# A change to a kernel

A Trainium2 kernel in raw Bass. Each change is traced through the code before it is run; then its result is given, and at the end why.

## The inputs

From the reference program:

~~~python
kernel_name = 'mk_sandwich_d1_jaxref_r8_e8cfbd'
_drawn_inputs = setup_inputs
def setup_inputs(seed: int=0):
    np.random.seed(seed)
    _w = jnp.asarray
    def _L0_attn_setup():
        import jax, jax.numpy as jnp
        import numpy as np
        NUM_HEADS = 16
        key = jax.random.key(seed)
        ks = jax.random.split(key, 11)
        B, S, D = (4, 128, 128)
        M = 128
        hd = D // NUM_HEADS
        s = 0.02
        return {'x': jax.random.normal(ks[0], (B, S, D), jnp.float32), 'Wq': jax.random.normal(ks[1], (D, D), jnp.float32) * s, 'bq': jax.random.normal(ks[2], (D,), jnp.float32) * s, 'Wk': jax.random.normal(ks[3], (D, D), jnp.float32) * s, 'bk': jax.random.normal(ks[4], (D,), jnp.float32) * s, 'Wv': jax.random.normal(ks[5], (D, D), jnp.float32) * s, 'bv': jax.random.normal(ks[6], (D,), jnp.float32) * s, 'Wo': jax.random.normal(ks[7], (D, D), jnp.float32) * s, 'bo': jax.random.normal(ks[8], (D,), jnp.float32) * s, 'rel_k': jax.random.normal(ks[9], (2 * M + 1, hd), jnp.float32), 'rel_v': jax.random.normal(ks[10], (2 * M + 1, hd), jnp.float32)}
    _L0_attn_in = _L0_attn_setup()
    def _L0_ffn_setup():
        import jax, jax.numpy as jnp
        import numpy as np
        E = 16
        H = 128
        F = 256
        TOP_K = 1
        B, S = (2, 128)
        key = jax.random.key(seed)
        ks = jax.random.split(key, 7)
        s = 0.02
        return {'hidden_states': jax.random.normal(ks[0], (B, S, H), jnp.float32), 'w_router': jax.random.normal(ks[1], (E, H), jnp.float32) * s, 'gate_up_proj': jax.random.normal(ks[2], (E, H, 2 * F), jnp.float32) * s, 'down_proj': jax.random.normal(ks[3], (E, F, H), jnp.float32) * s, 'w_gate': jax.random.normal(ks[4], (F, H), jnp.float32) * s, 'w_up': jax.random.normal(ks[5], (F, H), jnp.float32) * s, 'w_down': jax.random.normal(ks[6], (H, F), jnp.float32) * s}
    _L0_ffn_in = _L0_ffn_setup()
    _d = {'L0_attn_x': _L0_attn_in['x'], 'L0_attn_Wq': _L0_attn_in['Wq'], 'L0_attn_bq': _L0_attn_in['bq'], 'L0_attn_Wk': _L0_attn_in['Wk'], 'L0_attn_bk': _L0_attn_in['bk'], 'L0_attn_Wv': _L0_attn_in['Wv'], 'L0_attn_bv': _L0_attn_in['bv'], 'L0_attn_Wo': _L0_attn_in['Wo'], 'L0_attn_bo': _L0_attn_in['bo'], 'L0_attn_rel_k': _L0_attn_in['rel_k'], 'L0_attn_rel_v': _L0_attn_in['rel_v'], 'L0_ffn_w_router': _L0_ffn_in['w_router'], 'L0_ffn_gate_up_proj': _L0_ffn_in['gate_up_proj'], 'L0_ffn_down_proj': _L0_ffn_in['down_proj'], 'L0_ffn_w_gate': _L0_ffn_in['w_gate'], 'L0_ffn_w_up': _L0_ffn_in['w_up'], 'L0_ffn_w_down': _L0_ffn_in['w_down']}
    _x0 = _d['L0_attn_x']
    _d['L0_attn_x'] = jax.random.normal(jax.random.fold_in(jax.random.key(seed), 1), (16, 512, 128), dtype=_x0.dtype)
    del _x0
    return _d
def setup_inputs(seed=0):
    import zlib
    import numpy as np
    out = dict(_drawn_inputs(seed))
    spreads = {}
    factors = {'L0_attn_bq': 3.688, 'L0_attn_Wk': 4.338, 'L0_attn_bk': 8.0}
    for name, (base, spread) in spreads.items():
        noise = np.random.default_rng([zlib.crc32(name.encode()), seed]).standard_normal(out[name].shape)
        drawn = base * np.exp(spread * noise) if base else spread * noise
        out[name] = jnp.asarray(drawn.astype(out[name].dtype))
    for name, factor in factors.items():
        out[name] = (out[name] * factor).astype(out[name].dtype)
    return out
~~~

## The kernel

This version passes the check below. Parts that the changes do not touch are left out, as marked.

~~~python
from contextlib import ExitStack
import math
import concourse.bass as bass
import numpy as np
from concourse import mybir
F32 = mybir.dt.float32
F16 = mybir.dt.float16
I32 = mybir.dt.int32
U32 = mybir.dt.uint32
ACT = mybir.ActivationFunctionType
ALU = mybir.AluOpType
AX = mybir.AxisListType
B, S, D = 16, 512, 128
H, HD = 16, 8
M = 128
NP = B // 2
P = 128
NT = S // P
E, F = 16, 256
# ... lines 20 to 25 left out
TERMS = ((0, 0), (0, 1), (1, 0))
# ... lines 27 to 53 left out
WHOLE_ARRAY = (slice(0, P),)
COLUMN_TILES = tuple(slice(32 * c, 32 * c + 32) for c in range(4))
def attention(nc, out, x, Wq, bq, Wk, bk, Wv, bv, Wo, bo, rel_k, rel_v, w_router, gate_up, down, w_gate, w_up, w_down):
# ... lines 57 to 60 left out
    qt_d = dram("qt_d", [B * H, ROWS_HEAD, S], F16)
    qm_d = dram("qm_d", [B * H, HD, NU, len(TERMS), S], F16)
    qn_d = dram("qn_d", [B * P, NE8 * NT * 16], F16)
    kt_d = dram("kt_d", [B * H, ROWS_TERM, NT, 2, P], F16)
# ... lines 65 to 92 left out
def newton_step(eng, k, root, half, tmp, c15):
# ... lines 94 to 97 left out
    if k % 4 == 2:
        return eng.tensor_tensor(tmp[:], c15[:], tmp[:], ALU.subtract)
    return eng.tensor_tensor(root[:], root[:], tmp[:], ALU.mult)
def attention_phase(nc, ctx, a):
# ... lines 102 to 113 left out
    def part_of_shared(start, *shape):
        n = math.prod(shape)
        assert start + n <= shared_part.shape[1]
# ... lines 117 to 119 left out
    wqT, wkT, wvT, woT = (sb(n, [P, P]) for n in ("wqT", "wkT", "wvT", "woT"))
# ... lines 121 to 126 left out
    Wt = sb("Wt", [ROWS_REL, WT_W + 1], F16)
    Wn = sb("Wn", [P, WN_W + 1], F16)
    hmask = sb("hmask", [P, H])
    shared_part = sb("shared_part", [P, 4 * 1024 + 2 * 2048 + 2 * 2048 + 4 * 576 + Z_W * HD])
    part16 = shared_part[:].bitcast(F16)
    KC = [part16[0:ROWS_CON, 2048 * j:2048 * j + 2048].rearrange("p (b g v k) -> p b g v k", b=2, g=4, v=2) for j in range(NT)]
    QC = [part16[0:ROWS_CON, 8192 + 4096 * r:12288 + 4096 * r].rearrange("p (b g h q) -> p b g h q", b=2, g=4, h=4) for r in range(2)]
    QT = [part16[0:ROWS_REL, 16384 + 4096 * r:20480 + 4096 * r].rearrange("p (b h q) -> p b h q", b=2, h=H) for r in range(2)]
    VC = [shared_part[:, 12288 + 576 * j:12864 + 576 * j].rearrange("p (b v h n) -> p b v h n", b=2, v=2, h=H) for j in range(NT)]
# ... lines 136 to 140 left out
    we16 = we32.bitcast(F16)
    n16 = NE8 * H * 32
    Qb = [we16[:, n16 * r:n16 * (r + 1)].rearrange("p (e h q) -> p e h q", e=NE8, h=H) for r in range(2)]
    Qn = [we16[:, n16 * (2 + r):n16 * (3 + r)].rearrange("p (e h k) -> p e h k", e=NE8, h=H) for r in range(2)]
    kn = [we16[:, 4 * n16 + KN_W * r:4 * n16 + KN_W * (r + 1)] for r in range(2)]
    at = (4 * n16 + 2 * KN_W) // 2
    xt = [we32[:, at + S * r:at + S * (r + 1)].rearrange("p (t d) -> p t d", t=NT) for r in range(2)]
    qf = we32[:, at + 2 * S:at + 3 * S]
    kf = we32[:, at + 3 * S:at + 5 * S].rearrange("p (v k) -> p v k", v=2)
    assert at + 5 * S <= E * (2 * F + 2 * D)
    st = sb("st", [P, NT, 6])
    mv = sb("mv", [P, NT, 2])
    var = sb("var", [P, NT])
# ... lines 154 to 159 stand in the diff
    qm = ks[:].rearrange("p a t v k -> p (a t v k)")
    zrow = sb("zrow", [P, ROW])
    number_i = sb("number_i", [P, NT], I32)
    number = sb("number", [P, NT])
    vst = sb("vst", [P, NT, 2, H, 9])
    mx = sb("mx", [P, NT * 16])
    ms = sb("ms", [P, 2, NT * 16], F16)
    oA, oB, oS = (sb(n, [P, S]) for n in ("oA", "oB", "oS"))
    xr = sb("xr", [P, NT, D])
    y = sb("y", [P, NT, D])
    st2 = sb("st2", [P, NT, 6])
# ... lines 171 to 180 left out
    oh = sb("oh", [P, NT, E], F16)
    tri16 = sb("tri16", [P, P], F16)
    ones16 = sb("ones16", [P, P], F16)
# ... lines 184 to 205 left out
    sc = [pb(f"sc{r}", [P, S]) for r in range(2)]
    mix = [pb(f"mix{r}", [P, S]) for r in range(2)]
# ... lines 208 to 223 left out
    pad = sb("pad", [P, GROUP])
    st3 = [sb(f"st3{r}", [P, GROUP, 6]) for r in range(2)]
    mv3 = [sb(f"mv3{r}", [P, GROUP, 2]) for r in range(2)]
    var3, rstd3 = ([sb(f"{n}{r}", [P, GROUP]) for r in range(2)] for n in ("var3_", "rstd3_"))
    rtmp3 = sb("rtmp3", [P, GROUP])
    oidx_f = [sb(f"oidx_f{r}", [P, GROUP]) for r in range(OUT_RING)]
    oidx = [sb(f"oidx{r}", [P, GROUP], U32) for r in range(OUT_RING)]
    gu = [full[:].rearrange("p (c n) -> p c n", c=4) for full in (*sc, rel[1])]
    tr = [mix[r][:, 0:P] for r in range(2)]
    y_p = [pv[0][:, 0:D], pv[1][:, 0:D], rel[0][:, 0:D]]
    m = a["moe_sem"]
# ... lines 235 to 241 stand in the diff
             "dve_passed pool_passed sp_passed root root2 top_step sg_done number_step sg_step xs_done oh_rdy cnt_ps cnt_read al_step spot_rdy z_st "
             "x2T_st unit_ld0 unit_ld1 unit_ld2 unit_ld3 unit_gu unit_tick unit_silu unit_hid unit_dn unit_out unit_st0 unit_st1 unit_st2 unit_st3")
    s = {n: sem(n) for n in names.split()}
    x_ld = [s["x_ld0"], s["x_ld1"]]
    qn_ld = [s["qn_ld0"], s["qn_ld1"]]
    qc_ld = [s["qc_ld0"], s["qc_ld1"]]
    kc_ld = [s[f"kc_ld{j}"] for j in range(NT)]
    unit_ld = [s[f"unit_ld{r}"] for r in range(4)]
    unit_st = [s[f"unit_st{r}"] for r in range(4)]
    def by_tile(x, t):
        return x[:, P * t:P * t + P].rearrange("p (e g b) -> p e g b", e=NE8, g=GROUPS_T)
    def in_order(x, t):
        return x[:, P * t:P * t + P].rearrange("p (g e b) -> p e g b", e=NE8, g=GROUPS_T)
    def at_least(eng, name, value):
        if not (isinstance(value, int) and value <= 0):
            eng.wait_ge(s[name] if isinstance(name, str) else name, value)
# ... lines 258 to 263 left out
    for slot in range(SLOTS):
        shared.append(("row max", slot))
        for half in range(2):
            if slot - 64 * half in PREPARE_PE:
                shared.append(("prepare", half, PREPARE_PE[slot - 64 * half]))
        for half in range(2):
            if slot - FINISH[half] in FINISH_PE[half]:
                shared.append(("finish", half, FINISH_PE[half][slot - FINISH[half]]))
    assert len(shared) % 2 == 0
    place = {job: n for n, job in enumerate(shared)}
    def bank(*job):
        return mix[place[job] % 2]
# ... lines 276 to 280 left out
    def wait_for_bank(pe, job, i, prev, nxt, nxt2):
        n, turns_back = place[job] - 2, 0
        while True:
            if n < 0:
                if isinstance(i, int) and i == 0:
                    return
                n, turns_back = n + len(shared), 1
                nxt, nxt2 = True, nxt
                prev = not isinstance(i, int) or i > 1
            what, turn = shared[n], i - turns_back
            if what[0] == "row max" and nxt:
                pe.wait_ge(s["mx_done"], 128 * (turn + 1) + what[1] + 1)
# ... lines 293 to 298 stand in the diff
                c = 2 * turn - what[1]
                pe.wait_ge(*((s["ln_step"], 8 * c + 1), (s["x2T_ev"], c + 1), (s["lg_read"], c + 1), (s["cnt_read"], c + 1))[what[2]])
                return
            n -= 2
    wraw = [w_flat[0][:, 0:S * 4][:, P * n:P * n + P] for n in range(4)]
    wg_raw = w_flat[0][:, S * 4:S * 8]
    wr_raw = wg_raw[0:E, 6 * P:7 * P]
    gu_raw = [wg_raw[:, P * n:P * n + P] for n in range(6)]
    rkT = w_flat[1][0:HD, 0:S * 4][:, 0:2 * M + 1]
    rpad = w_flat[1][0:HD, 0:S * 4][:, 512:1024]
    tri = w_flat[1][:, S * 4:S * 8][:, 1024:1024 + P]
    rzero = w_flat[1][0:HD, 0:S * 4][:, 1024:1024 + P]
    rpart = [w_flat[1][0:HD, 0:S * 4][:, 1280 + 256 * n:1536 + 256 * n].bitcast(F16) for n in range(2)]
# ... lines 312 to 329 left out
    def _(sp):
        def load_x(n, b2):
            at_least(sp, "xn_done", 2 * n + b2 - 1)
            sp.dma_start(xt[b2][:], x[bass.ds(2 * n + b2, 1)].rearrange("o (t p) d -> p (o t) d", p=P)).then_inc(x_ld[b2], 16)
        load_x(0, 0)
        with nc.allow_non_contiguous_dma(reason="small tables, once"):
            ld = s["w_ld"]
            for n, W in enumerate((Wq, Wk)):
# ... lines 338 to 345 left out
            for n, W in enumerate((Wv, Wo)):
# ... lines 347 to 364 left out
        def load_wt():
            for u in range(NU):
                for t, (_, kp) in enumerate(TERMS):
                    r = u * len(TERMS) + t
                    c = OFF0 - WT_0 - u
                    sp.dma_start(Wt[r:ROWS_REL:NU * len(TERMS), 0:WT_W], rpart[kp][:, c:c + WT_W]).then_inc(s["wt_ld"], 16)
# ... lines 371 to 381 left out
        def store_qn(n, b2):
            c = 2 * n + b2
            sp.wait_ge(s["qsplit"], 3 * c + 2)
            sp.dma_start(qn_d[bass.ds(c * P, P)], qp[b2][:].rearrange("p e t b -> p (e t b)")).then_inc(s["qn_st"], 16)
        def store_q(n, b2):
            c = 2 * n + b2
            sp.wait_ge(s["qsplit"], 3 * c + 3)
            for tm, (qpart, _) in enumerate(TERMS):
# ... lines 390 to 400 left out
        def store_kv(n, b2):
            c = 2 * n + b2
            sp.wait_ge(s["ksplit"], 2 * c + 2)
            for tm, (_, kpart) in enumerate(TERMS):
                sp.dma_start(kt_d[bass.ds(c * H, H), HD * tm:HD * tm + HD].rearrange("h d t v k -> h d (t v k)"),
                             ks[:, kpart].rearrange("p t v k -> p (t v k)")).then_inc(s["ks_st"], 16)
            sp.wait_ge(s["v_ev"], c + 1)
# ... lines 408 to 479 left out
        def load_experts():
            sp.wait_ge(s["nat_ps"], 128 * NP)
            sp.wait_ge(s["ksplit"], 2 * B)
            sp.wait_ge(s["qsplit"], 3 * B)
            sp.wait_ge(s["k_ev"], B)
            sp.wait_ge(s["xn_done"], B)
# ... lines 486 to 552 left out
        sp.wait_ge(s["dve_set"], RPART_READY)
# ... lines 554 to 622 left out
            load_ysh(g)
        for g in range(2):
            load_x1(g)
        for g in range(2, GROUPS):
            load_ysh(g)
            if g + 1 < GROUPS:
                load_rows(g + 1)
            if g > 2:
                load_x1(g - 1)
        load_x1(GROUPS - 1)
    @block.tensor
    def _(pe):
# ... lines 635 to 640 stand in the diff
                pe.wait_ge(s["xn_done"], c + 1)
                for t in range(NT):
# ... lines 643 to 652 stand in the diff
                mm.then_inc(s["v_ps"], 1)
        pe.wait_ge(s["pool_set"], POOL_SET_DONE)
        pe.wait_ge(s["dve_set"], BOUNDS)
        transpose(mix[1][0:8, 0:P], bnd[:]).then_inc(s["bnd_ps"], 1)
        pe.wait_ge(s["act_zero"], ACT_ZEROES)
        pe.wait_ge(s["w_ld"], 16 * LOADS)
        for a in range(2):
            mm = transpose(rel[1][0:HD, M * a:M * a + M], rk_rows[:, a, :])
        mm.then_inc(s["rk_ps"], 1)
        prep(0, 0, 0, mix[0])
        pe.wait_ge(s["dve_set"], BOUNDS + 2)
        nc.tensor.matmul(mix[1][:, P:P + 8], ones[0:8, :], bnd8[:], start=True, stop=True).then_inc(s["bnd_ps"], 1)
        pe.wait_ge(s["dve_set"], SCALED)
        for n in range(2):
            mm = transpose(sc[0][:, P * n:P * n + P], wraw[n])
        mm.then_inc(s["pe_set"], 1)
        pe.wait_ge(s["w_ld2"], 16 * MORE_LOADS)
# ... lines 670 to 676 stand in the diff
        prep(0, 0, 3, mix[1])
        def late_weights():
            pe.wait_ge(s["w_ld3"], 16 * LATE_LOADS)
            pe.wait_ge(s["dve_set"], RPART_READY)
            for n in range(4):
                transpose(rel[0][:, P * n:P * n + P], gu_raw[n])
            for n in range(2):
                transpose(rel[1][:, P * n:P * n + P], gu_raw[4 + n])
            transpose(rel[1][:, 2 * P:2 * P + E], wr_raw).then_inc(s["pe_set"], 1)
        def natural(n, b2, k, nat, tiled):
            c = 2 * n + b2
            if k == 0:
                pe.wait_ge(s["k_ev"], c + 1)
# ... lines 690 to 699 left out
            parts = COLUMN_TILES if tiled else WHOLE_ARRAY
            for rows in parts:
                nc.tensor.matmul(nat[rows, :], lq[:, rows], kn[b2][:, at:at + S], start=True, stop=False, skip_group_check=True)
            for rows in parts:
                mm = nc.tensor.matmul(nat[rows, near], le[:, rows], Wn[:, x0:x0 + last - first], start=False, stop=True, skip_group_check=True)
            mm.then_inc(s["nat_ps"], 1)
        def scores(i, slot):
# ... lines 707 to 713 left out
            bank = sc[slot % 2]
            qc = QC[t % 2][:, b2]
            if not near:
                for keys in COLUMN_TILES:
                    mm = nc.tensor.matmul(bank[keys, :], KC[j][:, b2, q8, 1, keys], qc[:, q8], start=True, stop=True, skip_group_check=True)
            if near:
                view = bank[:].rearrange("p (h b u) -> p h b u", h=H, u=NU)
# ... lines 721 to 724 left out
                for g in range(4):
                    mm = nc.tensor.matmul(bank[:, P * g:P * g + P], KC[j][:, b2, g, 0, :], qc[:, g, :, 32 * q8:32 * q8 + 32],
                                          start=False, stop=(g == 3), skip_group_check=True)
            mm.then_inc(s["s_done"], 1)
        def values(i, tile, k):
# ... lines 730 to 741 left out
            for g in range(4):
                h = 4 * g + hh
                mm = nc.tensor.matmul(pv[b2][32 * g:32 * g + 9, P * hh:P * hh + P], VC[j][:, b2, 0 if near else 1, h, :],
                                      wt[:, :, b2, h, :],
                                      start=(j == 0 and hh == 0), stop=(j == NT - 1), skip_group_check=True)
            if near:
                for q32 in range(NS):
                    z0 = Z_0 + P * (j - t) - query_of(NB * q32 + k) - (NU - 1)
                    lv = Rv[:, z0:z0 + NU, :].rearrange("p u d -> p (u d)")
                    mm = nc.tensor.matmul(rel[k // 4][32 * q32:32 * q32 + 32, P * (k % 4):P * (k % 4) + P], lv,
                                          wt[:, q32, :, :, NU * k:NU * k + NU], start=(j == max(0, t - 1) and k % 4 == 0),
                                          stop=(j == min(NT - 1, t + 1)), skip_group_check=True)
            mm.then_inc(s["pv_done"], 1)
        def finish(n, b2, step, mix):
            c = 2 * n + b2
            if step == 0:
                pe.wait_ge(s["O_rdy"], c + 1)
                for t in range(NT):
                    mm = nc.tensor.matmul(mix[:, P * t:P * t + P], oB[:, P * t:P * t + P], woT[:], start=True, stop=True)
                mm.then_inc(s["op_ps"], 1)
            elif step == 1:
                pe.wait_ge(s["xn2_done"], c + 1)
                for t in range(NT):
                    mm = transpose(mix[:, P * t:P * t + P], xs[:, t, 0:D])
                mm.then_inc(s["x2T_ps"], 1)
# ... lines 767 to 771 left out
            else:
                pe.wait_ge(s["x2T_ev"], c + 1)
                for t in range(NT):
                    mm = nc.tensor.matmul(mix[:, E * t:E * t + E], x2T[:, P * t:P * t + P], wrT[:], start=True, stop=True)
                mm.then_inc(s["lg_ps"], 1)
        def turn(i, prev, nxt, nxt2):
            for slot in range(SLOTS):
                scores(i, slot)
                if nxt:
                    wait_for_bank(pe, ("row max", slot), i, prev, nxt, nxt2)
                    natural(i + 1, slot // 64, slot % 64, bank("row max", slot), abs(slot // 32 - slot // 8 % 4) > 1)
                for half in range(2):
                    if (nxt2 if half else nxt) and slot - 64 * half in PREPARE_PE:
                        job = ("prepare", half, PREPARE_PE[slot - 64 * half])
                        wait_for_bank(pe, job, i, prev, nxt, nxt2)
                        prep(i + 1 + half, 1 - half, job[2], bank(*job))
# ... lines 788 to 794 left out
                for half in range(2):
                    finish_at = (FINISH_PE if nxt else LAST_FINISH_PE)[half]
                    if (prev or half == 0) and slot - FINISH[half] in finish_at:
                        job = ("finish", half, finish_at[slot - FINISH[half]])
                        wait_for_bank(pe, job, i, prev, nxt, nxt2)
                        finish(i - half, half, job[2], bank(*job))
        def prologue(n, b2, step, mix):
            c = 2 * n + b2
            if step == 2:
                pe.wait_ge(s["q_ev"], c + 1)
            if step == 3:
                pe.wait_ge(s["k_read"], c + 1)
            prep(n, b2, step, mix)
        pe.wait_ge(s["sp_set"], 16 * NE8 // 2)
        pe.wait_ge(s["wn_ld"], 16 * NE8 // 2)
        pe.wait_ge(s["q_ev"], 1)
        pe.wait_ge(s["k_read"], 1)
        pe.wait_ge(s["v_ev"], 1)
        for k in range(128):
# ... lines 814 to 816 left out
            natural(0, k // 64, k % 64, (*mix, *sc)[k % 4], False)
# ... lines 818 to 822 left out
        pe.wait_ge(s["v_ev"], 3)
        pe.wait_ge(s["rv_ld"], 16 * RV_PARTS)
        pe.wait_ge(s["wt_ld"], 16 * NU * len(TERMS))
        pe.wait_ge(s["act_set"], 3)
# ... lines 827 to 829 left out
        def gates_and_ups(u):
            pe.wait_ge(unit_ld[u % 4], 16 * (u // 4 + 1))
            for c in range(2):
# ... lines 833 to 836 left out
                nc.tensor.matmul(sc[c][:], sgu[:, P * c:P * c + P], unit_x[u % 4], start=True, stop=True).then_inc(s["unit_tick"], 1)
                nc.tensor.matmul(pv[c][:], sgu[:, F + P * c:F + P * c + P], unit_x[u % 4], start=True, stop=True).then_inc(s["unit_gu"], 1)
        def downs(u):
# ... lines 840 to 843 left out
            for t in range(NT):
                for c in range(2):
                    mm = nc.tensor.matmul(rel[u % 2][:, P * t:P * t + P], unit_h[u % 2][:, c, P * t:P * t + P], sdn[:, c, :],
                                          start=(c == 0), stop=(c == 1), skip_group_check=True)
                if t % 2 == 0:
                    mm.then_inc(s["unit_tick"], 1)
            mm.then_inc(s["unit_dn"], 1)
# ... lines 851 to 885 left out
        def expert_gates(n):
# ... lines 887 to 893 left out
            for c in range(4):
                mm = nc.tensor.matmul(gu[n % 3][:, c, :], we[n % RING][:, P * c:P * c + P], sT[n % 4], start=True, stop=True)
            mm.then_inc(m["gu_ps"], 1)
        def expert_downs(n):
            pe.wait_ge(m["h_done"], n + 1)
            at_least(pe, m["y_ev"], n - 2)
            for c in range(2):
                mm = nc.tensor.matmul(y_p[n % 3], hT[n % 4][:, c, :], we[n % RING][:, 2 * F + D * c:2 * F + D * c + D], start=(c == 0), stop=(c == 1))
            mm.then_inc(m["y_ps"], 1)
        for n in range(SORTED):
            if n < SORTED - 2:
                transpose_rows(n + 2)
            expert_gates(n)
            if n >= 2:
                expert_downs(n - 2)
        for n in (SORTED - 2, SORTED - 1):
            expert_downs(n)
    @block.scalar
    def _(act):
        def prep(n, b2, step, mix):
# ... lines 914 to 919 stand in the diff
                act.wait_ge(s["q_ps"], c + 1)
                at_least(act, "qsplit", 3 * c)
                nc.scalar.activation(qf[:], mix[:], ACT.Identity, bias=bq_s[:, 0:1]).then_inc(s["q_ev"], 1)
            elif step == 2:
                act.wait_ge(s["k_ps"], c + 1)
                at_least(act, "ksplit", 2 * c)
                nc.scalar.activation(kf[:, 0, :], mix[:], ACT.Identity, bias=kb[:, 0:1]).then_inc(s["k_read"], 1)
            elif step == 3:
                act.wait_ge(s["k_read"], c + 1)
                at_least(act, "nat_ps", 64 * (c - 1))
                nc.scalar.copy(kn[b2][:, PLAIN_AT:LEFT_AT], kf[:, 0, :])
            elif step == 4:
                nc.scalar.activation(kn[b2][:, LEFT_AT:KN_W], kf[:, 0, 0:EDGE], ACT.Identity, bias=kb[:, 1:2])
            elif step == 5:
                nc.scalar.activation(kn[b2][:, 0:EDGE], kf[:, 0, S - EDGE:S], ACT.Identity, bias=kb[:, 2:3])
            else:
                nc.scalar.activation(kf[:, 1, 0:S // 2], kf[:, 0, 0:S // 2], ACT.Identity, bias=kb[:, 1:2])
                nc.scalar.activation(kf[:, 1, S // 2:S], kf[:, 0, S // 2:S], ACT.Identity, bias=kb[:, 2:3]).then_inc(s["k_ev"], 1)
        act.wait_ge(s["pool_set"], 2)
        for buf in (*pv, *rel):
            nc.scalar.activation(buf[:], ones[:, 0:1].broadcast_to([P, S]), ACT.Copy, scale=0.0).then_inc(s["act_zero"], 1)
        for buf in Qn:
            flat = buf[:].rearrange("p e h k -> p (e h k)").bitcast(F32)
            nc.scalar.activation(flat, ones[:, 0:1].broadcast_to([P, flat.shape[1]]), ACT.Copy, scale=0.0).then_inc(s["act_zero"], 1)
        def copy_weights(*pairs):
            for dst, src in pairs:
                view = dst[:].rearrange("p a b -> p (a b)") if len(dst.shape) == 3 else dst[:]
                ins = nc.scalar.copy(view, src)
# ... lines 948 to 954 stand in the diff
        def by_head(n, b2, half, heads):
            c = 2 * n + b2
            if heads[0] == 0:
                act.wait_ge(s["qsplit"], 3 * c + 2)
                at_least(act, "nat_ps", 64 * (c - 1) + 32 * (half + 1))
            src = qp[b2][:, :, 2 * half:2 * half + 2, :]
            for h in heads:
                ins = nc.scalar.activation(Qb[half][:, :, h, :].rearrange("p e (t b) -> p e t b", t=2), src, ACT.Copy, scale=hmask[:, h:h + 1])
            if heads[-1] == H - 1 or (n == 0 and b2 == 0 and half == 0):
                ins.then_inc(s["qb_done"], 1)
        def exponentials(i, slot):
# ... lines 966 to 970 left out
            if abs(tile // 4 - tile % 4) <= 1:
                weights, products = w[tile % 2][:, part, b2].rearrange("p h q -> p (h q)"), sc[slot % 2][:]
            else:
                weights = w[tile % 2][:, :, b2, 4 * part:4 * part + 4, :].rearrange("p u h q -> p h u q")
                products = sc[slot % 2][:].rearrange("p (h u q) -> p h u q", h=4, u=NS)
            nc.scalar.activation(weights, products, ACT.Exp, scale=escale[:, 0:1]).then_inc(s["exp_done"], 1)
        def outputs(n, t, b2):
            act.wait_ge(s["pv_done"], SLOTS * n + 32 * (t + 1) - (0 if b2 else 4))
            at_least(act, "o_st", O_STORES * (NT * n + t))
            nc.scalar.copy(pv_s[:, b2].rearrange("p h q -> p (h q)"), pv[b2][:]).then_inc(s["pv_ev"], 1)
        def finish(n, b2, step, mix):
            c = 2 * n + b2
            if step == 0:
# ... lines 984 to 986 left out
                nc.scalar.copy(x2T[:], mix[:]).then_inc(s["x2T_ev"], 1)
# ... lines 988 to 990 left out
        prep_at = {10: 0, 15: 1, 16: 2, 17: 3, 18: 4, 19: 5, 20: 6}
        finish_at = ({38: 0, 41: 1}, {44: 0, 49: 1})
        def turn(i, prev, nxt, nxt2):
            for slot in range(SLOTS):
# ... lines 995 to 1001 left out
                for half in range(2):
                    if (nxt2 if half else nxt) and slot - 64 * half in prep_at:
                        step = prep_at[slot - 64 * half]
                        prep(i + 1 + half, 1 - half, step, bank("prepare", half, min(step, 2)))
# ... lines 1006 to 1016 left out
                for half in range(2):
                    if (prev or half == 0) and slot - FINISH[half] in finish_at[half]:
                        finish(i - half, half, finish_at[half][slot - FINISH[half]], bank("finish", half, 1))
        prep(0, 0, 1, mix[0])
        for step in range(2, 7):
            prep(0, 0, step, sc[1])
        by_head(0, 0, 0, range(ACT_HEADS))
        for step in range(2):
            prep(0, 1, step, pv[0])
        by_head(0, 0, 1, range(H))
        for step in range(2, 7):
            prep(0, 1, step, pv[0])
        for half in range(2):
            by_head(0, 1, half, range(H))
        for step in range(7):
            prep(1, 0, step, pv[1])
        by_head(1, 0, 0, range(H))
        act.wait_ge(s["pe_set"], 3)
        copy_weights((sgu, rel[0][:]), (sdn, rel[1][:, 0:2 * P]), (wrT, rel[1][:, 2 * P:2 * P + E]))
# ... lines 1036 to 1038 left out
        def silu(u):
            for c in range(2):
                act.wait_ge(s["unit_gu"], 2 * u + c + 1)
                at_least(act, "unit_hid", 2 * u + c - 3)
                nc.scalar.activation(unit_act[u % 2][:, c, :], sc[c][:], ACT.Silu).then_inc(s["unit_silu"], 1)
        def copy_y(u):
            act.wait_ge(s["unit_dn"], u + 1)
            at_least(act, unit_st[u % 4], 16 * NT * (u // 4))
            nc.scalar.copy(unit_y[u % 4].rearrange("p t d -> p (t d)"), rel[u % 2][:]).then_inc(s["unit_out"], 1)
# ... lines 1048 to 1061 left out
        def expert_weights(n):
            at_least(act, m["y_ps"], n - RING + 1)
            e = act.value_load(eid[0:1, n:n + 1], min_val=0, max_val=E - 1)
            nc.scalar.copy(we[n % RING], WE[:, bass.ds(e, 1), :].rearrange("p o n -> p (o n)")).then_inc(m["we_done"], 1)
        def copy_rows(n):
            act.wait_ge(m["sT_ps"], n + 1)
            nc.scalar.copy(sT[n % 4], tr[n % 2]).then_inc(m["sT_ev"], 1)
# ... lines 1069 to 1086 left out
    def _(dve):
        count = [0]
        def link(ins):
            count[0] += 1
            ins.then_inc(s["dve_set"], 1)
            dve.wait_ge(s["dve_set"], count[0])
# ... lines 1093 to 1106 left out
            dve.wait_ge(s[step], base + 2)
            nc.vector.tensor_scalar(half[:], mean_var[:, :, 1], EPS, None, ALU.add).then_inc(s[step], 1)
        def normalize(dst, src, mean_var, rs, root, roots, tiles=range(NT)):
            if tiles[0] == 0:
                dve.wait_ge(s[root], roots + 1 + (LAST_ROOT_STEPS - 1) * max(0, roots + 1 - (4 * NP - 2)) * (root == "root2"))
            for t in tiles:
                ins = nc.vector.tensor_scalar(dst[:, t, :], src[:, t, :], mean_var[:, t, 0:1], rs[:, t:t + 1], ALU.subtract, ALU.mult)
            return ins
        def prep(n, b2, step, mix=None):
            c = 2 * n + b2
            if step < 2:
                if step == 0:
# ... lines 1119 to 1126 stand in the diff
                src = mix[:].rearrange("p (t h d) -> p t h d", t=NT, h=H)
                for v, tiles, far in ((0, slice(0, NT), 0), (1, slice(0, 2), 1), (2, slice(2, NT), 1)):
                    nt = tiles.stop - tiles.start
                    bias = vb[:, v:v + 1, :].rearrange("p o (h d) -> p o h d", d=HD).broadcast_to([P, nt, H, HD])
                    ins = nc.vector.tensor_tensor(vst[:, tiles, far, :, 0:HD], src[:, tiles], bias, ALU.add)
                ins.then_inc(s["v_ev"], 1)
        for step in range(2):
            prep(0, 0, step)
        dve.wait_ge(s["w_ld"], 16 * LOADS)
        link(nc.vector.memset(bnd[:], 0.0))
        for n, bias in ((0, bqr), (1, bkr[:, 0:1])):
            link(nc.vector.tensor_reduce(bnd[:, 4:5], wraw[n], AX.X, ALU.add, apply_absolute_value=True))
# ... lines 1139 to 1142 left out
        assert count[0] == BOUNDS
        prep(0, 0, 2)
# ... lines 1145 to 1148 left out
        assert count[0] == BOUNDS + 2
        dve.wait_ge(s["bnd_ps"], 2)
        link(nc.vector.tensor_copy(bmax[:], mix[1][:, P:P + 8]))
        link(nc.vector.tensor_copy(bnd[:, 4:5], bmax[:, 0:1]))
        link(nc.vector.tensor_tensor(bnd[:, 5:6], bmax[:, 1:2], bmax[:, 2:3], ALU.add))
        link(nc.vector.tensor_scalar(bnd[:, 6:8], bnd[:, 4:6], 2.0 ** -100, 2.0 ** 100, ALU.max, ALU.min))
        link(nc.vector.tensor_scalar(pw[:, 0:2].bitcast(I32), bnd[:, 6:8].bitcast(I32), 0x7F800000, None, ALU.bitwise_and))
        link(nc.vector.tensor_scalar(pw[:, 2:4].bitcast(I32), pw[:, 0:2].bitcast(I32), -1.0, float(266 << 23), ALU.mult, ALU.add))
        link(nc.vector.tensor_scalar(wraw[0], wraw[0], pw[:, 2:3], None, ALU.mult))
        link(nc.vector.tensor_scalar(wraw[1], wraw[1], pw[:, 3:4], None, ALU.mult))
        assert count[0] == SCALED
        link(nc.vector.tensor_scalar(bq_s[:], bqr, pw[:, 2:3], None, ALU.mult))
# ... lines 1161 to 1166 stand in the diff
        link(nc.vector.memset(rzero, 0.0))
        link(nc.vector.tensor_scalar(rpad[:, 0:OFF0 - M], rzero[:, 0:OFF0 - M], rkT[:, 0:1], None, ALU.add))
        link(nc.vector.tensor_copy(rpad[:, OFF0 - M:OFF0 + M + 1], rkT))
        link(nc.vector.tensor_scalar(rpad[:, OFF0 + M + 1:512], rzero[:, 0:512 - OFF0 - M - 1], rkT[:, 2 * M:2 * M + 1], None, ALU.add))
        link(nc.vector.tensor_copy(rpart[0], rpad))
        link(nc.vector.tensor_tensor(rpart[1], rpad, rpart[0], ALU.subtract))
        assert count[0] == RPART_READY
        dve.wait_ge(s["q_ev"], 1)
        for t in range(NT):
            ins = nc.vector.tensor_copy(by_tile(qs[:, 0, :], t), in_order(qf, t))
        ins.then_inc(s["qsplit"], 1)
        dve.wait_ge(s["qsplit"], 1)
        nc.vector.tensor_copy(qp[0][:], qs[:, 0, :].rearrange("p (t e b) -> p e t b", t=NT, e=NE8)).then_inc(s["qsplit"], 1)
        dve.wait_ge(s["qsplit"], 2)
# ... lines 1181 to 1183 left out
        for step in range(2):
            prep(0, 1, step)
# ... lines 1186 to 1190 left out
        prep(0, 0, 3, mix[1])
# ... lines 1192 to 1196 left out
        assert count[0] == DVE_SET_DONE
        dve.wait_ge(s["w_ld3"], 16 * LATE_LOADS)
        def row_max(n, b2, k, nat):
# ... lines 1200 to 1205 left out
            if k % 16 == 15:
# ... lines 1207 to 1212 left out
                nc.vector.scalar_tensor_tensor(out=ms[:, 1, cols], in0=mx[:, cols], scalar=MAXSCALE, in1=ms[:, 0, cols],
                                               op0=ALU.mult, op1=ALU.subtract).then_inc(s["ms_done"], 1)
# ... lines 1215 to 1299 left out
        def place_tokens(n, half, part, mix):
# ... lines 1301 to 1304 left out
            def link(k, ins):
                ins.then_inc(s["al_step"], 1)
# ... lines 1307 to 1328 left out
            elif part == 7:
                link(7, vec.scalar_tensor_tensor(out=new_rows, in0=rounded[:], scalar=ROUND, in1=filled[:], op0=ALU.subtract, op1=ALU.subtract))
# ... lines 1331 to 1338 left out
            elif part == 12:
                link(12, vec.scalar_tensor_tensor(out=first_row[:], in0=prefix[2][:, 8:], scalar=used[:, 0:1], in1=new_rows, op0=ALU.add, op1=ALU.subtract))
            elif part == 13:
                link(13, vec.tensor_tensor(used[:], used[:], prefix[2][:, 7 + E:8 + E], ALU.add))
            elif part == 14:
                link(14, vec.tensor_tensor(jump[:], first_row[:], filled[:], ALU.subtract))
# ... lines 1345 to 1359 left out
                link(20, vec.scalar_tensor_tensor(out=jump[:], in0=new_rows, scalar=0.0, in1=jump[:], op0=ALU.is_gt, op1=ALU.mult))
            elif part == 21:
                link(21, vec.tensor_tensor(running[:, 0, :], running[:, NT, :], jump[:], ALU.add))
            elif part == 22:
                link(22, vec.tensor_tensor(filled[:], filled[:], new_rows, ALU.add))
            elif part == 23:
                link(23, vec.tensor_tensor(filled[:], filled[:], jump[:], ALU.add))
            elif part == 24:
                link(24, vec.tensor_tensor(below[1][:], new_rows, first_row[:], ALU.add))
            elif part == 25:
                link(25, vec.tensor_scalar(below[0][:], first_row[:], tau[:, 0:1], None, ALU.is_le))
            elif part == 26:
# ... lines 1372 to 1378 stand in the diff
                     {9: 0, 16: 1, 17: 2, 18: 3, 19: 4, 22: 5, 25: 6, 26: 7, 28: 8, 30: 9, 31: 20, 34: 10, 35: 11, 37: 12, 41: 13, 42: 21, 46: 14, 48: 15, 49: 23, 50: 16, 51: 22})
        place_at = ([(42, 0)] + [(43 + part, part) for part in range(1, PLACE_STEPS + 1)],
                    [(54, 0)] + [(54 + part // 2, part) for part in range(1, PLACE_STEPS + 1)])
        def turn(i, prev, nxt, nxt2):
            for slot in range(SLOTS):
                if slot % 32 in OUTPUTS_AT:
                    which = OUTPUTS_AT.index(slot % 32)
                    if slot > 32:
                        outputs(i, slot // 32 - 1, which)
                    elif prev:
                        outputs(i - 1, NT - 1, which)
                if nxt:
# ... lines 1391 to 1397 stand in the diff
                        steps = last_finish_at if prev else first_finish_at
                    if since in steps:
                        step = steps[since]
                        finish(n, half, step, bank("finish", half, 0 if step == 6 else 2))
                    for at, part in place_at[half]:
                        if since == at:
                            place_tokens(n, half, part, bank("finish", half, 3))
        for k in range(128):
            row_max(0, k // 64, k % 64, (*mix, *sc)[k % 4])
            if k in PROLOGUE_DVE[0]:
                prep(0, 1, PROLOGUE_DVE[0][k], pv[0])
            if k in PROLOGUE_DVE[1]:
                prep(1, 0, PROLOGUE_DVE[1][k], pv[1])
        turns(dve, turn)
        for half in range(2):
# ... lines 1413 to 1421 left out
        for since, part in place_at[0]:
            if since >= SLOTS - FINISH[0]:
                place_tokens(last, 0, part, bank("finish", 0, 3))
# ... lines 1425 to 1499 left out
        def refine(f, k):
# ... lines 1501 to 1509 left out
            else:
# ... lines 1511 to 1519 left out
                else:
                    ins = nc.vector.scalar_tensor_tensor(out=root, in0=tmp, scalar=1.5, in1=root, op0=ALU.subtract, op1=ALU.mult)
            ins.then_inc(m["root3"], 1)
        def places(g):
# ... lines 1524 to 1528 left out
            nc.vector.scalar_tensor_tensor(out=oidx_f[g % OUT_RING][:], in0=num, scalar=1.0, in1=oidx_f[g % OUT_RING][:], op0=ALU.subtract, op1=ALU.max).then_inc(m["oidx_step"], 1)
            dve.wait_ge(m["oidx_step"], 2 * g + 2)
            nc.vector.tensor_copy(oidx[g % OUT_RING][:], oidx_f[g % OUT_RING][:]).then_inc(m["oidx_rdy"], 1)
        def expert_normalize(f, quarter):
# ... lines 1533 to 1537 left out
            for k in range(k0 + size // 4 * quarter, k0 + size // 4 * (quarter + 1)):
                ins = nc.vector.tensor_scalar(og[g % OUT_RING][:, k, :], yg[g % 2][:, k, :], mv3[g % 2][:, k, 0:1], rstd3[g % 2][:, k:k + 1], ALU.subtract, ALU.mult)
# ... lines 1540 to 1579 left out
    def _(pool):
# ... lines 1581 to 1597 left out
        def split_high(n, b2):
            c = 2 * n + b2
            pool.wait_ge(s["q_ev"], c + 1)
# ... lines 1601 to 1606 left out
            ins.then_inc(s["qsplit"], 1)
            pool.wait_ge(s["qsplit"], 3 * c + 1)
            pool.sem_inc(s["pool_passed"], 1)
            pool.tensor_copy(qp[b2][:], qs[:, 0, :].rearrange("p (t e b) -> p e t b", t=NT, e=NE8)).then_inc(s["qsplit"], 1)
        def split_rest(n, b2):
            c = 2 * n + b2
            for t in range(NT):
                ins = pool.tensor_tensor(by_tile(qs[:, 1, :], t), in_order(qf, t), by_tile(qs[:, 0, :], t), ALU.subtract)
            ins.then_inc(s["qsplit"], 1)
            at_least(pool, "ks_st", 48 * c)
            pool.sem_inc(s["pool_passed"], 1)
            for part in range(2):
# ... lines 1619 to 1630 left out
                for tm, (qpart, _) in enumerate(TERMS):
# ... lines 1632 to 1636 left out
            pool.wait_ge(s["k_ev"], c + 1)
            pool.sem_inc(s["pool_passed"], 1)
            src = kf[:].rearrange("p v (t k) -> p t v k", t=NT)
            pool.tensor_copy(ks[:, 0], src).then_inc(s["ksplit"], 1)
            pool.wait_ge(s["ksplit"], 2 * c + 1)
            pool.tensor_tensor(ks[:, 1], src, ks[:, 0], ALU.subtract).then_inc(s["ksplit"], 1)
# ... lines 1643 to 1645 left out
        def root(n, b2):
            c = 2 * n + b2
            pool.wait_ge(s["xn_step"], 3 * c + 3)
            at_least(pool, "xn_done", c)
# ... lines 1650 to 1695 left out
        pool.wait_ge(s["dve_set"], RPART_READY)
# ... lines 1697 to 1737 left out
                pool.wait_ge(m["y_ps"], min(SORTED, GROUP * g + k0 + size + STORE_AT + k))
                pool.indirect_dma_start(out.rearrange("b s d -> (b s) d"), bass.IndirectOffsetOnAxis(ap=oidx[g % OUT_RING][:, k0 + k:k0 + k + 1], axis=0),
                                        og[g % OUT_RING][:, k0 + k, :], None, bounds_check=TOK - 1, oob_is_err=False).then_inc(out_st[g % OUT_RING], 16)
        for f in range(len(ENDINGS)):
            store_rows(f)
        pool.wait_ge(scat, 64 * 2 * NP)
        for r in range(4):
            pool.wait_ge(unit_st[r], 16 * NT * (UNITS // 4))
        for r in range(OUT_RING):
            pool.wait_ge(out_st[r], 16 * GROUP * len(range(r, GROUPS, OUT_RING)))
POOL_SET_DONE = 10
# ... lines 1749 to 1755 stand in the diff
ZEROED_FIRST = 5 + E
ZEROED = ZEROED_FIRST + 1
LAST_ROOT_STEPS = 3 + 12
PLACE_STEPS = 27
ROUND = 1.5 * 2.0 ** 30
QN_LOADS = 16 * NE8
QC_LOADS = 16 * 5
RV_PARTS = 6
QM_STORES = 16 * 3
KC_LOADS = 16 * 5
O_STORES = 16 * (8 + 16)
ZERO_TILES = 16
ZERO_AT = ((12, 28, 44, 92, 108), (12, 28, 44, 60, 76))
ZERO_STORES = 16 * (SORTED // ZERO_TILES)
PREPARE_PE = {10: 0, 15: 1, 16: 2, 21: 3}
# ... lines 1771 to 1777 stand in the diff
LOAD_O = (79, 16)
SCATTER_AT = (34, 98)
SCATTER_STEP = (4, 2)
FIRST_TILES, LAST_TILES = range(0, NT // 2), range(NT // 2, NT)
MOE_SEMS = ("scat we_ld cnt_ps2 cnt_step eid_rdy iotas xs_ld0 xs_ld1 x1_ld0 x1_ld1 ysh_ld0 ysh_ld1 sT_ps sT_ev we_done gu_ps silu_done "
            "h_done y_ps y_ev sum0 st0_step mv0_step st_step mv_step dve_passed2 pool_passed2 fin_step root3 oidx_step oidx_rdy out_rdy out_st0 out_st1 out_st2")
OUT_RING = 3
RING = 7
GROUP = 8
GROUPS = SORTED // GROUP
ROW = 2 * D + 1
# ... lines 1789 to 1802 left out
def kernel(**inputs):
# ... lines 1804 to 1814 left out
    for i, (shape, dtype) in enumerate(_OUTS):
        dt = _mybir.dt.from_np(_np.dtype(dtype))
        outs.append(nc.dram_tensor(f"out_{i}_dram", shape, dt, kind="ExternalOutput").ap())
    attention(nc, *outs, *args)
    r = _run(nc, [arrays], core_ids=[0])
    got = tuple(r.results[0][f"out_{i}_dram"] for i in range(len(_OUTS)))
    return got[0]
~~~

## The check

Each version is built for the chip and then run in the instruction-level simulator with its race detector on. The run must end, and the outputs must be finite and agree with the reference within bounds. A version can fail by a data race, a semaphore race, a deadlock, NaN or inf, wrong values, a read of memory that it has not written, or a refusal by the build. The simulator fills memory that was never written with NaN and refuses most reads of bytes that still belong to an earlier tile.

## Change 1, to the kernel above

~~~diff
--- before.py
+++ after.py
@@ -154,6 +154,8 @@
     rstd = sb("rstd", [P, NT])
     xn = sb("xn", [P, NT, D])
     xnT = sb("xnT", [P, S])
+    x_parts = [xn[:].rearrange("p t d -> p (t d)").bitcast(F16)[:, S * r:S * r + S] for r in range(2)]
+    wq_parts, wk_parts = ([full[:].bitcast(F16)[:, P * r:P * r + P] for r in range(2)] for full in (wqT, wkT))
     qs = sb("qs", [P, 2, S], F16)
     qp = [sb(f"qp{r}", [P, NE8, NT, 16], F16) for r in range(2)]
     ks = sb("ks", [P, 2, NT, 2, P], F16)
@@ -235,7 +237,7 @@
     xs_ld, x1_ld, ysh_ld = ([m[f"{n}{r}"] for r in range(2)] for n in ("xs_ld", "x1_ld", "ysh_ld"))
     out_st = [m[f"out_st{r}"] for r in range(OUT_RING)]
     names = ("w_ld w_ld2 w_ld3 tab act_zero bnd_ps rk_ps qb_dve wn_ld pool_set dve_set act_set pe_set sp_set wt_ld rv_ld zeroed kc_zeroed "
-             "x_ld0 x_ld1 xn_step xn_done xT_ps xnT_rdy q_ps q_ev k_ps k_read k_ev v_ps v_ev qsplit ksplit "
+             "x_ld0 x_ld1 xn_step xn_done xT_ps xhi_rdy xlo_rdy xnT_rdy q_ps q_ev k_ps k_read k_ev v_ps v_ev qsplit ksplit "
              "qs_st qn_st qm_step qm_rdy qm_st ks_st vs_st qb_done qn_ld0 qn_ld1 nat_ps mx_done ms_step ms_done ms_st "
              "qc_ld0 qc_ld1 kc_ld0 kc_ld1 kc_ld2 kc_ld3 s_done exp_done pv_done pv_ev rel_ev o_st "
              "o_ld o_step O_rdy op_ps ln_step x1_done xn2_done x2T_ps x2T_ev lg_ps lg_read lg_ev "
@@ -293,6 +295,8 @@
                 return
             if what[0] == "prepare" and (nxt2 if what[1] else nxt):
                 c = 2 * turn + (4 if what[1] else 3)
+                if what[2] == 0:
+                    pe.wait_ge(s["xlo_rdy"], c + 1)
                 pe.wait_ge(s[("xnT_rdy", "q_ev", "k_read", "v_ev")[what[2]]], c + 1)
                 return
             if what[0] == "finish" and (prev or what[1] == 0):
@@ -635,6 +639,10 @@
         def transpose(out_, in_):
             k = in_.shape[0]
             return nc.tensor.transpose(out_, in_, ident[0:k, 0:k])
+        def product(out_, weights):
+            for k, (wpart, xpart) in enumerate(TERMS):
+                mm = nc.tensor.matmul(out_[:], weights[wpart], x_parts[xpart], start=(k == 0), stop=(k == len(TERMS) - 1))
+            return mm
         def prep(n, b2, step, mix):
             c = 2 * n + b2
             if step == 0:
@@ -643,10 +651,11 @@
                     mm = transpose(mix[:, P * t:P * t + P], xn[:, t, :])
                 mm.then_inc(s["xT_ps"], 1)
             elif step == 1:
+                pe.wait_ge(s["xlo_rdy"], c + 1)
                 pe.wait_ge(s["xnT_rdy"], c + 1)
-                nc.tensor.matmul(mix[:], wqT[:], xnT[:], start=True, stop=True).then_inc(s["q_ps"], 1)
+                product(mix, wq_parts).then_inc(s["q_ps"], 1)
             elif step == 2:
-                nc.tensor.matmul(mix[:], wkT[:], xnT[:], start=True, stop=True).then_inc(s["k_ps"], 1)
+                product(mix, wk_parts).then_inc(s["k_ps"], 1)
             else:
                 for t in range(NT):
                     mm = nc.tensor.matmul(mix[:, P * t:P * t + P], xnT[:, P * t:P * t + P], wvT[:], start=True, stop=True)
@@ -670,7 +679,7 @@
         for n in range(2):
             mm = transpose(rel[0][:, P * n:P * n + P], wraw[2 + n])
         mm.then_inc(s["pe_set"], 1)
-        pe.wait_ge(s["act_set"], 1)
+        pe.wait_ge(s["dve_set"], WEIGHT_PARTS)
         prep(0, 0, 1, mix[0])
         prep(0, 0, 2, sc[1])
         pe.wait_ge(s["act_set"], 2)
@@ -914,6 +923,7 @@
             c = 2 * n + b2
             if step == 0:
                 act.wait_ge(s["xT_ps"], c + 1)
+                nc.scalar.copy(x_parts[0], mix[:]).then_inc(s["xhi_rdy"], 1)
                 at_least(act, "v_ps", c)
                 nc.scalar.copy(xnT[:], mix[:]).then_inc(s["xnT_rdy"], 1)
             elif step == 1:
@@ -948,7 +958,7 @@
             ins.then_inc(s["act_set"], 1)
         prep(0, 0, 0, mix[0])
         act.wait_ge(s["pe_set"], 1)
-        copy_weights((wqT, sc[0][:, 0:P]), (wkT, sc[0][:, P:2 * P]))
+        copy_weights((wq_parts[0], sc[0][:, 0:P]), (wk_parts[0], sc[0][:, P:2 * P]))
         act.wait_ge(s["pe_set"], 2)
         copy_weights((wvT, rel[0][:, 0:P]), (woT, rel[0][:, P:2 * P]))
         act.wait_ge(s["dve_set"], BIASES)
@@ -1119,8 +1129,11 @@
                     dve.wait_ge(x_ld[b2], 16 * (n + 1))
                 moments(xt[b2], st, mv, var, rstd, 3 * c, "xn_step", step)
             elif step == 2:
-                at_least(dve, "xT_ps", c)
+                at_least(dve, "k_ps", c)
                 normalize(xn, xt[b2], mv, rstd, "root", c).then_inc(s["xn_done"], 1)
+            elif step == 4:
+                dve.wait_ge(s["xhi_rdy"], c + 1)
+                nc.vector.tensor_tensor(x_parts[1], mix[:], x_parts[0], ALU.subtract).then_inc(s["xlo_rdy"], 1)
             else:
                 dve.wait_ge(s["v_ps"], c + 1)
                 at_least(dve, "vs_st", 16 * c)
@@ -1161,6 +1174,11 @@
         link(nc.vector.tensor_scalar(kb[:, 0:1], bkr[:, 0:1], pw[:, 3:4], None, ALU.mult))
         link(nc.vector.tensor_scalar(kb[:, 1:3], bkr[:, 1:3], pw[:, 3:4], None, ALU.mult))
         assert count[0] == BIASES
+        prep(0, 0, 4, mix[0])
+        dve.wait_ge(s["act_set"], 1)
+        for n, parts in enumerate((wq_parts, wk_parts)):
+            link(nc.vector.tensor_tensor(parts[1], sc[0][:, P * n:P * n + P], parts[0], ALU.subtract))
+        assert count[0] == WEIGHT_PARTS
         dve.wait_ge(s["rk_ps"], 1)
         link(nc.vector.tensor_scalar(rkT[:, 0:2 * M], rel[1][0:HD, 0:2 * M], pw[0:HD, 3:4], None, ALU.mult))
         link(nc.vector.tensor_scalar(rkT[:, 2 * M:2 * M + 1], bkr[0:HD, 2:3], pw[0:HD, 3:4], None, ALU.mult))
@@ -1372,7 +1390,7 @@
                 link(26, vec.scalar_tensor_tensor(out=below[0][:], in0=below[1][:], scalar=tau[:, 0:1], in1=below[0][:], op0=ALU.is_le, op1=ALU.subtract))
             elif part == 27:
                 link(27, vec.tensor_tensor(owner[:], owner[:], below[0][:], ALU.subtract))
-        prep_at = ({1: 0, 2: 1, 7: 2, 21: 3}, {-19: 0, -18: 1, -13: 2, 21: 3})
+        prep_at = ({1: 0, 2: 1, 7: 2, 11: 4, 21: 3}, {-19: 0, -18: 1, -13: 2, 11: 4, 21: 3})
         first_finish_at = {7: 1, 8: 2, 9: 3, 10: 4, 11: 0, 12: 5, 15: 6, 17: 7, 20: 8}
         last_finish_at = {7: 1, 8: 2, 9: 3, 10: 4, 11: 0, 12: 5, 20: 6, 21: 7, 23: 8}
         finish_at = ({2: 1, 6: 2, 7: 3, 8: 4, 11: 0, 12: 5, 15: 6, 17: 7, 20: 8, 26: 9, 27: 20, 28: 10, 30: 11, 32: 12, 36: 13, 37: 21, 39: 14, 40: 15, 41: 23, 42: 16, 43: 22},
@@ -1391,7 +1409,8 @@
                     row_max(i + 1, slot // 64, slot % 64, bank("row max", slot))
                 for half in range(2):
                     if (nxt2 if half else nxt) and slot - 64 * half in prep_at[half]:
-                        prep(i + 1 + half, 1 - half, prep_at[half][slot - 64 * half], bank("prepare", half, 3))
+                        step = prep_at[half][slot - 64 * half]
+                        prep(i + 1 + half, 1 - half, step, bank("prepare", half, 0 if step == 4 else 3))
                 for n, half, since in finishing(slot, i, prev):
                     steps = finish_at[half]
                     if n == i and since < 26 and not (prev and nxt):
@@ -1749,7 +1768,8 @@
 BOUNDS = 8 + 8
 SCALED = BOUNDS + 3 + 7
 BIASES = SCALED + 3
-RPART_READY = BIASES + 8
+WEIGHT_PARTS = BIASES + 2
+RPART_READY = WEIGHT_PARTS + 8
 DVE_SET_DONE = RPART_READY + 3 + 3 + 2
 ACT_ZEROES = 4 + 2
 ACT_HEADS = 4
@@ -1771,7 +1791,7 @@
 FINISH_PE = ({15: 0, 38: 1, 39: 2, 42: 3}, {25: 0, 44: 1, 46: 2, 54: 3})
 LAST_FINISH_PE = ({20: 0, 38: 1, 39: 2, 42: 3}, FINISH_PE[1])
 PROLOGUE_PE = ({4: 0, 12: 1, 18: 2, 30: 3}, {68: 0, 72: 1, 80: 2, 90: 3})
-PROLOGUE_DVE = ({2: 2, 33: 3}, {20: 0, 21: 1, 62: 2, 93: 3})
+PROLOGUE_DVE = ({2: 2, 11: 4, 33: 3}, {20: 0, 21: 1, 62: 2, 71: 4, 93: 3})
 BY_HEAD = (1, 10, 6, 14)
 OUTPUTS_AT = (5, 8)
 FINISH = (85, 24)
~~~

### Trace

1. The hunks, in order.
 - `x_parts` puts two F16 halves over `xn`. `wq_parts` and `wk_parts` put two F16 halves over `wqT` and `wkT`.
 - Two semaphores appear, `xhi_rdy` and `xlo_rdy`.
 - `wait_for_bank` adds an `xlo_rdy` wait for ("prepare", half, 0).
 - PE gains `product` (three F16 matmuls), and q and k use it. Step 1 waits `xlo_rdy`. The setup wait becomes `dve_set >= WEIGHT_PARTS`.
 - ACT copies `x_parts[0]` from `mix` before `xnT`, and copies the weight high parts.
 - DVE step 2 waits `k_ps` instead of `xT_ps`. A new step 4 writes `x_parts[1]`. Two linked subtractions make the weight low parts.
 - Tables: step 4 at slot 11 in both halves, and at prologue k = 11 and 71. `WEIGHT_PARTS = BIASES + 2`.

2. Sizes. `xn` is 4*128 fp32 = 2048 bytes per partition, or 1024 F16. The halves are 0:512 and 512:1024. `wqT` is 128 fp32 = 256 F16, with halves 0:128 and 128:256. Each fits exactly and the halves are disjoint. No SBUF is added. The `names` string and `MOE_SEMS` together hold fewer than the 256 semaphores on the core, of which some are reserved, even with two more.

3. Does ACT write `x_parts[0]` while PE still transposes from `xn`? ACT waits `xT_ps >= c + 1`, carried by the last of the four transposes. The Trainium skill (TensorE) says matmuls complete in program order, so all four have read. DVE writes `x_parts[1]` only after `xhi_rdy >= c + 1`, which follows the same wait. Closed.

4. Can the next `normalize` overwrite halves still in use? It waits `k_ps >= c`, so the k product of chunk c-1 has completed, and the q product precedes it on PE. For c=0 the wait is skipped. For c=1 at k=2, `k_ps` is 1 from `prep(0, 0, 2, sc[1])`. For c=2 at k=62, PE gave the second `k_ps` at k=18. In a turn, slot 7 needs the k of the previous turn's slot 80, and slot 51 needs that of slot 16. The v product reads `xnT`, not `xn`. Neither race nor cycle follows.

5. Does q read both parts when written? Step 1 waits `xlo_rdy` and `xnT_rdy` at c+1. `xlo_rdy` follows `xhi_rdy`, so both halves are covered. Step 2 comes later on the same queue with the parts unchanged. `xnT` is still guarded by `at_least(act, "v_ps", c)`, and v is now its only PE reader.

6. Bank reuse of prepare 0. At slot 10 PE issues row max 10 and then prepare 0. Row max 11 takes the other bank, and row max 12 takes the prepare bank. `wait_for_bank` gives c = 2*turn+3 for half 0 and 2*turn+4 for half 1, which match `2*(i+1)+1` and `2*(i+2)`. It then waits both `xlo_rdy` and `xnT_rdy`, so both readers are done. DVE names the same bank with `0 if step == 4 else 3`. In the prologue, q overwrites `pv[0]` at k=12 and `pv[1]` at k=72, each after both waits.

7. Could slot 11 deadlock? DVE does `row_max` 11, then waits `xhi_rdy`, which needs PE slot 10 and ACT slot 10. PE's row max 12 waits for DVE step 4, and nothing step 4 needs comes after that. Half 1 has PE at 74 and DVE at 75, the same pattern. In the prologue ACT reaches c=1 step 0 after `by_head(0, 0, 0, ...)`. PE transposes at k=4, DVE subtracts at k=11, and PE needs it at k=12. For c=2, ACT needs `nat_ps >= 64` in `by_head`, then the transposes of k=68. DVE subtracts at k=71 and PE uses the result at k=72. `v_ps >= 2` came at k=30. No loop closes.

8. Setup. PE transposes into `sc[0]` and increments `pe_set`. ACT copies both high parts, and `act_set` becomes 1. DVE waits `act_set >= 1`, so its reads of `sc[0]` and `parts[0]` are ordered. PE waits `dve_set >= WEIGHT_PARTS` before q. The replaced `act_set >= 1` is implied by the DVE chain. The `link` count is BIASES + 2, since `prep(0, 0, 4, mix[0])` does not count; the assert agrees. `mix[0]` still holds the transposed x, because `prep(0, 0, 1, mix[0])` comes after these waits. DVE needs nothing from PE later than `pe_set` 1 before it gets there. ACT's BIASES wait comes after its high copies and DVE reaches BIASES without them. The constants used later move by 2 with `RPART_READY`.

9. Operands. DVE subtracts one PSUM and one SBUF input into F16 in SBUF, and at most one tensor input is in PSUM. Both matmul operands are F16, and the 512 output columns fill one bank. Only the first of three has `start=True`, so the other two accumulate over bits it just set. `copy_weights` takes a 2-D `dst` through `dst[:]`.

10. Values. `TERMS` is hi*hi, hi*lo, lo*hi, and the dropped lo*lo term is about 2^-22 relative. The `266 << 23` arithmetic scales the bound to around 2^12 to 2^13, so a single weight lies far below the F16 limit and its residual is well above subnormal noise. Normalized x is at most about 11. No overflow follows.

11. Do ACT and DVE read the transpose bank together? `xhi_rdy` fires after ACT's first copy. ACT then reads `mix` again for `xnT`, while DVE step 4 waits only `xhi_rdy`. Nothing orders these two reads. The Trainium skill (PSUM) says even read against read on one bank and quadrant collides on the chip. For c=0 DVE arrives long after ACT's second copy. In turns DVE reaches step 4 after `row_max` 11, one slot after ACT's copies, though no wait forces it. As memory accesses they are two reads, with no write between them. Whether the check reports such a pair cannot be settled from the printed lines. This stays the open risk.

12. Weighing. Every write is ordered against its readers, counts and constants agree, and the waits make no cycle. The riskiest new write is `x_parts[0]` over `xn`, closed by `xT_ps >= c + 1` on one side and `k_ps >= c` on the other. The one residual is the unordered pair of PSUM reads, possible but not certain to be met. The forecast is a pass, with a bank conflict as the alternative.

Verdict before the run: it passes the check (chance of passing: 77 in 100).

### Result

The version failed with a data race.

~~~text
PsumBankConflict: PSUM bank conflict (core 0): DVE READ(mix0) and the earlier Activation READ(mix0) both use PSUM bank 2, partitions 0-31, and nothing orders them: the earlier instruction is Activation instruction #8 and engine DVE is only synchronized with Activation instructions through #7.
Prior Instruction I-27411 : ACT TensorCopy out=[dt.float32@xnT_set:[[512, 128], [1, 512]]] in=[dt.float32@mix0_set:[[512, 128], [1, 512]]]  update:S[xnT_rdy]++1
Current Instruction I-32601 : DVE TensorTensor wait:S[xhi_rdy]>=1 out=[dt.float16@xn_set+512:[[1024, 128], [1, 512]]] in=[dt.float32@mix0_set:[[512, 128], [1, 512]], dt.float16@xn_set:[[1024, 128], [1, 512]]] op=AluOpType.subtract  update:S[xlo_rdy]++1
~~~

## Trying a fix

Step 11 found it. For c = 0, I-27411 is ACT's `xnT` copy of `mix0` (#8); I-32601 is DVE step 4, whose `xhi_rdy` wait orders it only after #7. The subtraction must wait for the second reader's `xnT_rdy >= c + 1`; this covers every chunk.

~~~diff
--- before.py
+++ after.py
@@ -1134,4 +1134,5 @@
             elif step == 4:
                 dve.wait_ge(s["xhi_rdy"], c + 1)
+                dve.wait_ge(s["xnT_rdy"], c + 1)
                 nc.vector.tensor_tensor(x_parts[1], mix[:], x_parts[0], ALU.subtract).then_inc(s["xlo_rdy"], 1)
             else:
~~~

`xnT_rdy` completes after ACT's second read, so both ACT copies precede DVE's read in setup, prologue and turns. ACT waits only `v_ps >= c`, for the previous chunk's v product, which PE issues before this chunk's transposes, so no cycle appears. The weight copies already signal after both reads. No buffer or count moves. A left-out line or a later conflict hidden by the early stop remains possible, but a pass is likely. Chance of passing: 86 in 100.

The patched version passed the check.

The pass confirms that ordering DVE's read after ACT's second copy clears the conflict; the version was not run on a chip. The patch cures the fault. It leaves the `xhi_rdy` wait implied. The forecast's "ACT waits only `v_ps >= c`" holds for the wait between ACT's two copies; before the first copy the step also has `act.wait_ge(s["xT_ps"], c + 1)`, which the `xhi_rdy` wait already depended on.

## Why change 1 failed

The rule is that two engines must be ordered on one PSUM bank and quadrant, reads included. It comes from the check's message and from the Trainium skill's PSUM page. Before the change ACT alone read the transposed x there, and PE waited `xnT_rdy` before reusing the bank.

By that page, overlapping reads raise `PSUM_COLLISION` and mostly return wrong data. A run on a chip could go wrong whenever the reads overlap.

The trace in hindsight. Step 11 found the exact pair, then discounted it. Its sentence "Whether the check reports such a pair cannot be settled from the printed lines" let the forecast stay a pass. The PSUM page it cites already makes read against read a conflict, and no printed wait orders the pair.

Its remark that "For c=0 DVE arrives long after ACT's second copy" argues from timing, and c=0 is the chunk that the check reported. "One slot after ACT's copies" is also only a place in each engine's program: no printed line makes `row_max` 11 wait on the second ACT copy, and DVE's next wait is released by the first of the two.

Step 3 closed on `xhi_rdy` for the `xn` bytes only and did not ask what ACT still read from `mix`. Step 12 ranked an absent order as "possible but not certain to be met". The patched version supplies that order with one wait.

To carry over. When a change signals after the first of two reads of a PSUM bank and lets another engine read the same bank and quadrant on the signal, treat the second read against the new one as a bank conflict unless a wait orders them, however far apart they seem in time.
